# A change to a kernel

A Trainium2 kernel in raw Bass. Each change is traced through the code before it is run; then its result is given, and at the end why.

## The inputs

The reference program's inputs, by name, type and shape:

~~~text
x: float32 [4, 32, 128, 128]
L0_conv_norm1_w: float32 [1]
L0_conv_norm1_b: float32 [1]
L0_conv_Kcw: float32 [1, 32, 32, 17, 2]
L0_conv_Ksw: float32 [32, 1]
L0_conv_Qcw: float32 [1, 32, 32, 17, 2]
L0_conv_Qsw: float32 [32, 1]
L0_conv_Vcw: float32 [1, 32, 32, 17, 2]
L0_conv_Vsw: float32 [32, 1]
L0_conv_Pcw: float32 [32, 1, 64, 33, 2]
L0_conv_Psw: float32 [1, 32]
L0_conv_attn_w: float32 [1]
L0_conv_attn_b: float32 [1]
L0_conv_norm2_w: float32 [1]
L0_conv_norm2_b: float32 [1]
L0_conv_m0cw: float32 [1, 1, 64, 33, 2]
L0_conv_m0sw: float32 [1, 1]
L0_conv_m1cw: float32 [1, 1, 64, 33, 2]
L0_conv_m1sw: float32 [1, 1]
L0_conv_mon_w: float32 [1]
L0_conv_mon_b: float32 [1]
L1_attn_Wq: float32 [128, 128]
L1_attn_Wk: float32 [128, 128]
L1_attn_Wv: float32 [128, 128]
L1_ffn_gate_w: float32 [64, 128]
L1_ffn_gate_b: float32 [64]
L1_ffn_weight1: float32 [64, 129, 512]
L1_ffn_weight2: float32 [64, 513, 128]
~~~

## The kernel

This version passes the check below. Parts that the changes do not touch are left out, as marked.

~~~python
import numpy as np
import concourse.bass as bass
from concourse import mybir
from collections import defaultdict
from contextlib import ExitStack
F32 = mybir.dt.float32
F16 = mybir.dt.float16
BF16 = mybir.dt.bfloat16
ALU = mybir.AluOpType
ACT = mybir.ActivationFunctionType
AX = mybir.AxisListType
B, T, H, W = 4, 32, 128, 128
N = B * T
# ... lines 14 to 29 left out
NT = T
D = W
EX, HID, TOPK = 64, 512, 8
EG = 4
NEG = -1e30
SCALE = float(D) ** -0.5
# ... lines 36 to 41 stand in the diff
    return g * (g + 1)
def attention_plan():
    chunks, first, last = defaultdict(list), {}, {}
    s = left = UB * B
    for b in reversed(range(B)):
        for g in reversed(range(8)):
            due = UB * b + first_unit(g) - 3
# ... lines 49 to 56 left out
                    chunks[s].insert(0, (b, g, t, k))
                    left -= w
            first[b, g] = s
# ... lines 60 to 70 stand in the diff
                want.append((UB * b + first_unit(g + 2), UB * b + first_unit(g + 1) + 2, ("out", b, g, h), None))
    s = min(w[1] for w in want)
    while want:
        able = [w for w in want if w[1] <= s and (w[3] is None or w[3] in made)]
        if able:
            job = min(able)
            want.remove(job)
# ... lines 78 to 82 left out
CONST_LAYOUT = [("ident", 128), ("ones", 128), ("group", 128), ("mask", 128), ("fh", 66), ("fwr", 132), ("fwi", 132),
                ("ih", 128), ("iw", 128)]
def shape_constants():
# ... lines 86 to 89 left out
    c["ident"] = np.eye(128)
# ... lines 91 to 108 left out
        self.eng, self.sem, self.base, self.n = eng, sem, 0, 0
    def later(self, ins):
        self.n += 1
        ins.then_inc(self.sem, 1)
        self.eng.wait_ge(self.sem, self.base + self.n)
def conv_attn_hybrid(nc, io, out):
    with ExitStack() as ctx:
# ... lines 116 to 118 left out
        def sem(name):
            if name not in sems:
                sems[name] = ctx.enter_context(nc.semaphore(name))
            return sems[name]
        CW = sum(w for _, w in CONST_LAYOUT)
        U = sb("U", [128, N, W])
        V = sb("V", [128, 128 * 128])
        A = sb("A", [128, 2 * KX, N])
# ... lines 127 to 129 left out
        ST = sb("ST", [128, N, 6])
        MI = sb("MI", [128, 2128])
        PS = ctx.enter_context(nc.psum_tensor("PS", [128, 8, 512], F32))
# ... lines 133 to 138 left out
        ident, ones = cst["ident"], cst["ones"]
# ... lines 140 to 142 left out
        Af = A[:].rearrange("p k n -> p (k n)")
        Vn = V[:].rearrange("p (n w) -> p n w", w=W)
# ... lines 145 to 163 left out
        Pbt, Mt = (ST[:].rearrange("p n k -> p (n k)")[:, 128 * i:128 * i + 128] for i in range(2))
        rmx = mi(NH)
        lay = mi(8)
        WS = mi(8 * 128).rearrange("p (k n) -> p k n", k=8)
# ... lines 168 to 172 left out
        XET = Uf[:, 5376:9600].rearrange("p (k n) -> p k n", n=N)
# ... lines 174 to 179 left out
        YB = Uf[:, 0:8448].rearrange("p (c b k m) -> p c b k m", c=2, b=B, k=3)
        XR = Af.rearrange("p (c b k m) -> p c b k m", c=2, b=B, k=3)
# ... lines 182 to 184 left out
        WN = MI[:, 4 * KX:6 * KX].rearrange("p (l x) -> p l x", l=2)
        wrow = MI[0:1, 624:880].rearrange("p (l k c) -> p l k c", l=2, c=2)
        AM = Af.rearrange("p (c x n) -> p c x n", c=2, n=N)
        dc_part, image_var, image_rstd, image_diag = WS[:, 2, :], WS[:, 3, :], WS[:, 6, :], WS[:, 7, :]
        MV = WS[:, 0:2, :].rearrange("p k n -> p (k n)")
        root_args = [rc[:, 0:4], istat[:, 2:3], WS[:, 3, :], WS[:, 5, :], image_var, image_var, WS[:, 3, :]]
        XS = Af[:, 0:M]
        WP = V[0:NH, 0:2 * M].rearrange("p (k x c) -> p k x c", k=KY, c=2)
        QKV = V[0:NH, 4224:7488].rearrange("p (w k x c) -> p w k x c", w=3, k=LK, c=2)
        P3 = V[0:NH, 7488:13824].rearrange("p (k m) -> p k m", k=3)
        CR = V[0:NH, 13824:14368]
        CI = V[0:NH, 14368:14912]
        T1 = V[0:NH, 14912:15456]
        T2 = V[0:NH, 15456:16000]
# ... lines 199 to 206 stand in the diff
        ident16, mask16 = (WS[:, 4, 64 * i:64 * i + 64].bitcast(BF16) for i in range(2))
        identh = WS[:, 5, 0:64].bitcast(F16)
        AF = [Af, Z[:].rearrange("p c m -> p (c m)")]
# ... lines 210 to 217 left out
        tka, tkb = AF[1][:, 5360:5488], AF[1][:, 5488:5616]
# ... lines 219 to 223 left out
        WN3 = AF[1][:, 4480:4864].rearrange("p (c h) -> p c h", c=3)
        bmax = AF[1][:, 4864:4880]
        gmx = AF[1][:, 4884:4892].rearrange("p (q k) -> p q k", q=2)
        tkr = AF[1][:, 4896:5024]
        tkn = AF[1][:, 5024:5152]
        gwT = AF[1][:, 5152:5216]
        gwn = AF[1][0:EX, 5216:5344]
        gbs = AF[1][:, 5344:5345]
        top8 = AF[1][:, 5352:5360]
        stf = ST[:].rearrange("p n k -> p (n k)")
        poolT = stf[:, 0:EX * B + 28]
        b2n = AF[1][:, 5616:5744]
        outE = AF[1][:, 5744:6256].rearrange("p (q b o) -> p q b o", q=2, b=2)
        NF2, NTR, NIM = 11, 17, 32
        BY_DVE = {g for g in range(NTR) if g % 8 == 7}
        def rows_by(layer, k):
            by = lambda l, i: "i1_dve" if i % 5 in ((1, 3) if l == 1 else (2,)) else "i1_sc"
            mine = by(layer, k)
            return mine, sum(by(l, i) == mine for l in range(1, layer + 1) for i in range(NIM if l < layer else k + 1))
        NU = UB * B
        jobs, chunks = attention_plan()
        slots = range(min(jobs), max(jobs) + 4)
        row = [jobs[s] for s in slots if s in jobs]
        turn = {j: n for n, j in enumerate(row)}
        chunk_no = {c: n for n, c in enumerate(c for s in slots for c in chunks[s])}
        kind_no = {j: sum(i[0] == j[0] for i in row[:n]) for n, j in enumerate(row)}
        group_no = {(b, g): 8 * b + g for b in range(B) for g in range(8)}
        units = [(b, g, j) for b in range(B) for g in range(8) for j in range(2 * g + 2)]
        def key_tiles(u):
            b, g, j = units[u]
            at, out = 0, []
            for k in (2 * j, 2 * j + 1):
                q = 128 * max(0, k - 4 * g)
                out.append((k, q, at, 512 - q))
                at += 512 - q
            return out
# ... lines 260 to 268 stand in the diff
        MN = AF[1][:, 0:TOK].rearrange("p (t e) -> p t e", e=2 * EX)
        VG = V[:].rearrange("p (c k x) -> p c k x", c=4, k=2)
        W1B = VG[:, :, 0, :].rearrange("p c (e h) -> p c e h", e=EG)
        W2B = VG[:, :, 1, :].rearrange("p c (e k o) -> p c e k o", e=EG, k=4)
        B1T = MI[:, 0:EX * 4].rearrange("p (e k) -> p e k", k=4)
        HB = WS[:, 2, :].rearrange("p (c x) -> p c x", c=2)
        HG = [WS[:, 3, 0:96], WS[:, 6, 0:96]]
        OT = WS[:, 4:6, :].rearrange("p k n -> p (k n)").rearrange("p (b e) -> p b e", b=B)
        HP = [DB[:, 0, :], DB[:, 1, :]]
        RB = [DB[:, 2, 0:D], DB[:, 2, D:2 * D]]
        NG = EX // EG
        def sync_l1(sp):
# ... lines 281 to 283 left out
            for g in range(NG):
# ... lines 285 to 288 left out
                e = slice(EG * g, EG * g + EG)
# ... lines 290 to 292 left out
            for s in range(8):
                sp.wait_ge(sem("fin_ready"), 4 * s + 4)
                for b in range(2 * (s // 4), 2 * (s // 4) + 2):
                    i = T * b + 8 * (s % 4)
                    sp.dma_start(out_nat[:, i:i + 8, :], U[:, i:i + 8, :]).then_inc(sem("out_done"), 16)
# ... lines 298 to 307 stand in the diff
                if n:
                    before = row[n - 1]
                    done = {"kt": "kt_ev", "qp": "ql_ev", "m": "ml_ev", "out": "os_ev"}[before[0]]
                    pe.wait_ge(sem(done), kind_no[before] + 1)
# ... lines 312 to 317 stand in the diff
            def project(job):
# ... lines 319 to 324 stand in the diff
            def turn_maxima(job):
                _, b, g, _ = job
                pe.wait_ge(sem("mr_ready"), group_no[b, g] + 1)
                for t in range(4):
                    mm = pe.matmul(PS[0:1, 7, 128 * t:128 * t + 128], mr[:, g % 2, t:t + 1], ident, start=True, stop=True)
# ... lines 330 to 338 left out
                pe.wait_ge(sem("ql_ev"), 8 * b + g + 1)
# ... lines 340 to 350 left out
            def scores(u, i):
# ... lines 352 to 359 left out
                ks, qs = slice(128 * k, 128 * k + 128), slice(512 * g + q, 512 * g + 512)
# ... lines 361 to 449 left out
            def turn_hidden(g):
# ... lines 451 to 453 left out
                for k in range(4):
                    mm = pe.transpose(PS[:, 2 + g % 2, 128 * k:128 * k + 128], HP[g % 2][:, k:HID:4], ident)
# ... lines 456 to 465 left out
            def turn_result(g):
# ... lines 467 to 469 left out
                pe.transpose(PS[:, 6 + g % 2, 0:128], RB[g % 2], ident).then_inc(sem("rt_mm"), 1)
# ... lines 471 to 480 left out
            for q in range(2):
                mm = pe.transpose(PS[:, 4, 128 * q:128 * q + 128], OT[:, 2 * q:2 * q + 2, :].rearrange("p b e -> p (b e)"), ident)
            mm.then_inc(sem("oe_mm"), 1)
            pe.wait_ge(sem("oe_ready"), 1)
            for g in range(8 * B):
                q, t = g // 16, 2 * (g % 16)
                if g >= 4:
                    pe.wait_ge(sem("fin_ready"), g - 3)
                for j in range(2):
# ... lines 490 to 501 stand in the diff
                    ins = pool.tensor_scalar(x[:, t, :], U[:, n, :], tka[:, n:n + 1], tkb[:, n:n + 1], ALU.mult, ALU.add)
                pool_steps.later(ins)
                pool_steps.later(pool.memset(x[:, :, 0:1], 32.0 * KUP))
                pool.tensor_copy(XHL[b % 2][0][:, 4 * c:4 * c + 4, :], x).then_inc(sem("xh_pool"), 1)
            def add_out(job):
# ... lines 507 to 513 left out
                pool_steps.later(ins)
                u = U[:, NT * b + 4 * g + 2 * h:NT * b + 4 * g + 2 * h + 2, :]
                pool.tensor_tensor(u, u, x, ALU.add).then_inc(sem("or_ready"), 1)
            for s in slots:
                for b in range(B):
                    for c in range(8):
                        if prep_slot(b, c) == s and (b or c % 2):
# ... lines 521 to 533 stand in the diff
            def exponentials(u):
                w = width(u)
                s = PSf[:, 1024 * (u % 2):1024 * (u % 2) + w]
# ... lines 537 to 539 left out
                act.activation(EX32[u % 2][:, 0:w], s, ACT.Exp, scale=SCALE / (QUP * KUP), bias=pb).then_inc(sem("ex_ev"), 1)
                if u >= 3:
                    act.wait_ge(sem("pv_mm"), u - 2)
                act.activation(EHI[u % 3][:, 0:w], s, ACT.Exp, scale=SCALE / (QUP * KUP), bias=pb).then_inc(sem("hi_ev"), 1)
# ... lines 544 to 550 left out
            for s in slots:
# ... lines 552 to 555 left out
                if s in jobs:
                    kind, b, x, y = job = jobs[s]
                    if kind == "kt":
                        act.wait_ge(sem("kt_mm"), kind_no[job] + 1)
                        act.activation(KHL[b % 2][y][:, 1024 * x:1024 * x + 1024], PS[:, 7, :].bitcast(F16), ACT.Copy).then_inc(sem("kt_ev"), 1)
                    elif kind == "qp":
                        act.wait_ge(sem("qp_mm"), kind_no[job] + 1)
                        act.activation(QHL[b % 2][0][:, 512 * x:512 * x + 512], PS[:, 7, :], ACT.Copy, scale=QUP / (AUP * KUP)).then_inc(sem("qh_ev"), 1)
                    elif kind == "m":
                        act.wait_ge(sem("m_mm"), kind_no[job] + 1)
                        act.activation(QHL[b % 2][0][0:1, 512 * x:512 * x + 512], PS[0:1, 7, :], ACT.Copy, scale=-1.0 / (32.0 * KUP)).then_inc(sem("mh_ev"), 1)
# ... lines 567 to 569 left out
                        if n >= 2:
                            act.wait_ge(sem("or_ready"), n - 1)
                        act.activation(OTM[n % 2], PS[:, 7, :].rearrange("p (j d) -> p j d", j=2)[:, :, 0:130], ACT.Copy).then_inc(sem("os_ev"), 1)
# ... lines 573 to 579 stand in the diff
                for j in range(i, i + 4):
                    ins = act.activation(U[:, j, :], U[:, j, :], ACT.Identity, scale=tkr[:, j:j + 1], bias=tkn[:, j:j + 1])
                ins.then_inc(sem("xn_ready1"), 1)
            def gate_exp(q):
                act.wait_ge(sem("gm_ready"), q + 1)
                act.activation(LG[q], LG[q], ACT.Exp, bias=gmx[:, q, 0:1], accum_out=gmx[:, q, 1:2]).then_inc(sem("gexp_ready"), 1)
# ... lines 586 to 614 left out
        def fold_weights(dve, later):
            dve.wait_ge(sem("l1w_in"), 16 * 8)
            later(dve.tensor_copy(w0, WN3[:, :, 0]))
            for i in range(3):
# ... lines 619 to 624 stand in the diff
            dve.tensor_copy(WV[:, 0:128], PS[:, 1, 128:256])
            dve.memset(WV[:, 129:130], 0.0)
            dve.tensor_scalar(WV[:, 128:129], ident[:, 0:1], 1.0 / 32.0, None, ALU.mult)
            dve.tensor_copy(gwT, PS[:, 1, 384:384 + EX])
            dve.tensor_copy(identh, ident)
            dve.tensor_copy(ident16, ident)
# ... lines 631 to 648 stand in the diff
            dve.wait_ge(sem("norm_ready"), 1)
            def normalize(b, c):
                x = stage(b, c).rearrange("p (t d) -> p t d", d=D)
                for t in range(4):
                    n = NT * b + 4 * c + t
                    ins = dve.tensor_scalar(x[:, t, :], U[:, n, :], tka[:, n:n + 1], tkb[:, n:n + 1], ALU.mult, ALU.add)
                later(ins)
                dve.memset(x[:, :, 0:1], 32.0 * KUP).then_inc(sem("xn_dve"), 1)
            def split_low(b, c):
# ... lines 658 to 664 left out
                dve.tensor_tensor(lo, x, hi, ALU.subtract).then_inc(sem("tl_ready"), 1)
# ... lines 666 to 684 left out
            def finish_job(job):
                kind, b, x, y = job
                t = slice(512 * x, 512 * x + 512)
                if kind == "qp":
                    dve.wait_ge(sem("qh_ev"), kind_no[job] + 1)
                    dve.scalar_tensor_tensor(QHL[b % 2][1][:, t], PS[:, 7, :], QUP / (AUP * KUP), QHL[b % 2][0][:, t], ALU.mult, ALU.subtract).then_inc(sem("ql_ev"), 1)
                elif kind == "m":
                    dve.wait_ge(sem("mh_ev"), kind_no[job] + 1)
                    dve.scalar_tensor_tensor(QHL[b % 2][1][0:1, t], PS[0:1, 7, :], -1.0 / (32.0 * KUP), QHL[b % 2][0][0:1, t], ALU.mult, ALU.subtract).then_inc(sem("ml_ev"), 1)
                elif kind == "out":
                    n = kind_no[job]
                    dve.wait_ge(sem("os_ev"), n + 1)
                    dve.reciprocal(rd[:, n % 2, :], OTM[n % 2][:, :, 128]).then_inc(sem("rd_ready"), 1)
            def out_stats(job):
                _, b, g, h = job
                dve.wait_ge(sem("or_ready"), kind_no[job] + 1)
                for n in range(NT * b + 4 * g + 2 * h, NT * b + 4 * g + 2 * h + 2):
                    ins = dve.bn_stats(ST[:, n, :], U[:, n, :])
                return ins
            normalize(0, 0)
            for s in slots:
# ... lines 706 to 713 left out
                for b in range(B):
                    for c in range(8):
                        if prep_slot(b, c) + (1 if b else 0) == s:
                            if b == 0 and c in (2, 4, 6):
                                normalize(0, c)
# ... lines 719 to 727 stand in the diff
                for j in range(i, i + 4):
                    ins = dve.tensor_scalar(U[:, j, :], U[:, j, :], tkr[:, j:j + 1], tkn[:, j:j + 1], ALU.mult, ALU.add)
# ... lines 730 to 739 left out
            def pooled(q):
                return dve.tensor_copy(poolT[:, 0:EX * B].rearrange("p (e b) -> p e b", b=B)[:, :, 2 * q:2 * q + 2],
# ... lines 742 to 755 left out
            dve.memset(poolT[:, EX * B:], 0.0)
            for q in range(2):
                dve.wait_ge(sem("gexp_ready"), q + 1)
                later(dve.reciprocal(gmx[:, q, 2:3], gmx[:, q, 1:2]))
# ... lines 760 to 773 left out
            def take_hidden(g):
# ... lines 775 to 777 left out
                dve.tensor_tensor(HB[:, g % 2, :].rearrange("p (e k b) -> p e k b", e=EG, k=4),
                                  PS[:, 2 + g % 2, :].rearrange("p (k e r b) -> p r e k b", k=4, e=EG, b=B)[:, 0],
                                  B1T[:, EG * g:EG * g + EG, :].unsqueeze(3).broadcast_to([128, EG, 4, B]), ALU.add).then_inc(sem("h_ev"), 1)
# ... lines 781 to 785 left out
            def place_result(g):
                dve.wait_ge(sem("rt_mm"), g + 1)
                dve.tensor_copy(OT[:, :, EG * g:EG * g + EG], PS[:, 6 + g % 2, 0:128].rearrange("p (e r b) -> p r b e", e=EG, b=B)[:, 0]).then_inc(sem("ot_ev"), 1)
# ... lines 789 to 835 left out
        def forward_evacs(eng, layer, mmsem, scale):
# ... lines 837 to 853 left out
        def _(sp):
# ... lines 855 to 857 left out
            sp.dma_start(V[0:NH, 0:2 * M], io["L0_conv_Pcw"].rearrange("n o k x c -> n (o k x c)")).then_inc(sem("w_in"), 16)
# ... lines 859 to 880 left out
            for i in range(4):
                sp.dma_start(V[:, 4096 * i:4096 * (i + 1)], x_img[:, 4096 * i:4096 * (i + 1)]).then_inc(sem("xi_in"), 16)
# ... lines 883 to 914 left out
            for i, n in enumerate("qkv"):
                sp.dma_start(WN3[:, i, :], io[f"L1_attn_W{n}"]).then_inc(sem("l1w_in"), 16)
            sp.dma_start(gwn, io["L1_ffn_gate_w"]).then_inc(sem("l1w_in"), 16)
            for h in range(2):
                sp.dma_start(b2n[EX * h:EX * h + EX], io["L1_ffn_weight2"][:, HID, :]).then_inc(sem("l1w_in"), 16)
            for b2 in range(2):
                sp.dma_start(gbs[EX * b2:EX * b2 + EX], io["L1_ffn_gate_b"].unsqueeze(1)).then_inc(sem("l1w_in"), 16)
# ... lines 922 to 928 left out
        def _(pool):
            pool_steps = Steps(pool, sem("pool_step"))
            pool.wait_ge(sem("src_ready"), NIM // 2)
            pool.wait_ge(sem("src_odd"), NIM // 2)
            for i in range(N):
                ins = pool.tensor_scalar(U[:, i, :], U[:, i, :], WS[:, 4, i:i + 1], WS[:, 5, i:i + 1], ALU.mult, ALU.add)
            ins.then_inc(sem("a_kept"), 1)
            pool.wait_ge(sem("a_kept"), 1)
            for k in range(16):
                pool.wait_ge(sem(f"xr_in{k % 3}"), 16 * (k // 3 + 1))
                u = U[:, 8 * k:8 * k + 8, :]
# ... lines 940 to 952 stand in the diff
            pe.wait_ge(sem("consts_in"), 16)
            def half_forward(layer, k, src, bank_evac):
# ... lines 955 to 970 left out
            def weighted_modes(layer):
# ... lines 972 to 977 left out
                for g in range(NTR):
                    if g >= 4:
                        pe.wait_ge(sem("am_ev"), NTR * (layer - 1) + g - 3)
                    for x in range(2 * g, min(2 * g + 2, KX)):
                        for c in range(2):
                            mm = pe.matmul(PS[:, g % 4, 256 * (x % 2) + 128 * c:256 * (x % 2) + 128 * c + 128], Zk[:, c:c + 2, :, x], ident,
# ... lines 984 to 992 left out
            def plain_modes(layer):
                pe.wait_ge(sem("z_ready"), layer + 1)
                for g in range(NTR):
                    if g >= 4:
                        emptied(pe, "tr_ev", g - 4, layer, NTR)
                    for i in range(4 * g, min(4 * g + 4, 2 * KX)):
                        c, kx = divmod(i, KX)
                        mm = pe.matmul(PS[:, g % 4, 128 * (i % 4):128 * (i % 4) + 128], Zk[:, c:c + 2, :, kx], ident,
# ... lines 1001 to 1003 left out
            def inverse(layer):
# ... lines 1005 to 1028 left out
                    mm.then_inc(sem("i2_mm"), 1)
                rows(0)
                for k in range(NIM):
# ... lines 1032 to 1037 stand in the diff
                for q in range(2):
                    half_forward(0, 2 * c + q, lambda j: XN[:, c % 3, 4 * q + j, :], "f1_ev")
                pe.wait_ge(sem("xsq"), c + 1)
# ... lines 1041 to 1044 left out
            for c, src in enumerate((CR, CI)):
                for k in range(NLC):
                    w = min(128, ML - 128 * k)
                    mm = pe.transpose(PS[0:w, 5, 160 * c + 32 * k:160 * c + 32 * k + 32], src[:, 128 * k:128 * k + w], ident[0:NH, 0:NH])
# ... lines 1049 to 1054 left out
            pe.transpose(PS[:, 7, 0:128], SG[:, 6, :], ident)
            pe.transpose(PS[:, 7, 128:256], SG[:, 7, :], ident).then_inc(sem("once_mm"), 1)
            forward(0, "f2_mm_x")
            pe.wait_ge(sem("once_dve"), MADE["xe"])
            for g in range(9):
                if g >= 3:
                    pe.wait_ge(sem("xet_ev"), g - 2)
                for k in range(4 * g, min(4 * g + 4, 33)):
                    mm = pe.transpose(PS[:, g % 3, 128 * (k % 4):128 * (k % 4) + 128], Uf[:, 128 * k:128 * k + 128], ident)
# ... lines 1064 to 1066 left out
            for c in range(2):
                for k in range(NLC):
                    w = min(128, ML - 128 * k)
                    mm = pe.transpose(PS[0:w, (3, 4, 7)[(5 * c + k) // 4], 128 * ((5 * c + k) % 4):128 * ((5 * c + k) % 4) + 128],
                                      XL[:, c, 128 * k:128 * k + w], ident)
# ... lines 1072 to 1092 left out
            pe.transpose(PS[:, 6, 0:128], SG2, ident).then_inc(sem("once_mm"), 1)
# ... lines 1094 to 1129 left out
            for layer in (1, 2):
                for k in range(32):
                    if layer == 1 and k % 2:
                        pe.wait_ge(sem("src_odd"), k // 2 + 1)
                    else:
                        pe.wait_ge(sem("src_ready"), k // 2 + 1 if layer == 1 else NIM // 2 + k + 1)
# ... lines 1136 to 1142 left out
        def _(act):
            st = Steps(act, sem("act_step"))
            def root():
                root.n += 1
                act.wait_ge(sem("var_ready"), root.n)
                v = root_args[root.n - 1]
                act.activation(v, v, ACT.Sqrt).then_inc(sem("root_ready"), 1)
# ... lines 1150 to 1163 left out
            act.activation(XE, Z[:, 0:2, :], ACT.Copy, scale=float(np.sqrt(2.0))).then_inc(sem("xe_scaled"), 1)
# ... lines 1165 to 1195 left out
            def inverse_evacs(layer):
                for g in range(1, NTR, 2) if layer == 0 else ():
                    act.wait_ge(sem("tr_mm"), layer * NTR + g + 1)
                    act.activation(Af[:, 512 * g:512 * (g + 1)], PS[:, g % 4, :], ACT.Copy).then_inc(sem("tr_ev1"), 1)
# ... lines 1200 to 1203 left out
                for k in range(NIM):
# ... lines 1205 to 1208 left out
                    if layer:
                        if rows_by(layer, k)[0] == "i1_sc":
                            for j in range(4):
                                ins = act.activation(DB[0:66, k % 3, 128 * j:128 * j + 128], PS[0:66, 4 + k % 2, 128 * j:128 * j + 128],
                                                     ACT.Copy, scale=image_rstd[0:66, 4 * k + j:4 * k + j + 1])
# ... lines 1214 to 1219 left out
                if layer == 1:
                    gelu(NIM - 1)
            def gelu(k):
                act.wait_ge(sem("y1_ready"), k + 1)
                v = Vn[:, 4 * k:4 * k + 4, :]
# ... lines 1225 to 1229 left out
            for k in range(1, NIM, 2):
                for i in range(4 * k, 4 * k + 4):
                    ins = act.activation(Vn[:, i, :], U[:, i, :], ACT.Identity, scale=WS[:, 6, i:i + 1], bias=WS[:, 7, i:i + 1])
                ins.then_inc(sem("src_odd"), 1)
            for layer in (1, 2):
                act.wait_ge(sem("a_ready"), layer + 1)
                forward_evacs(act, layer, "f2_mm_m", 1.0)
# ... lines 1237 to 1247 stand in the diff
            st = Steps(dve, sem("dve_step"))
            later = st.later
            dve.wait_ge(sem("w_in"), 16 * (4 + 8 + 10))
            neg, pos = slice(33, 64), slice(31, 0, -1)
# ... lines 1252 to 1263 left out
            WPf = V[0:NH, 0:2 * M].rearrange("p (m c) -> p m c", c=2)
# ... lines 1265 to 1280 left out
            flat = V[0:NH, 4224:7488].rearrange("p (w m c) -> p w m c", w=3, c=2)
# ... lines 1282 to 1306 left out
            dve.tensor_reduce(G8[:, 4:8], m2.rearrange("p (b t) -> p b t", b=B), AX.X, ALU.add).then_inc(sem("once_dve"), 1)
# ... lines 1308 to 1312 left out
            dve.tensor_scalar(rv, rv, EPS, None, ALU.add).then_inc(sem("var_ready"), 1)
            dve.wait_ge(sem("root_ready"), 1)
# ... lines 1315 to 1340 left out
            dve.tensor_scalar(istat[:, 2:3], istat[:, 2:3], EPS, None, ALU.add).then_inc(sem("var_ready"), 1)
            dve.wait_ge(sem("root_ready"), 2)
# ... lines 1343 to 1401 left out
            for b in range(B):
                s = slice(32 * b, 32 * b + 32)
# ... lines 1404 to 1408 left out
            dve.scalar_tensor_tensor(Mt, Pbt, alpha, ident, ALU.mult, ALU.add).then_inc(sem("once_dve"), 1)
            dve.wait_ge(sem("once_mm"), ONCE["mix1"])
            dve.tensor_copy(istat[:, 0:1], PS[:, 7, 0:1]).then_inc(sem("once_dve"), 1)
            def value_sums(r):
                m = slice(MR * r, MR * r + MR)
# ... lines 1414 to 1431 left out
            Um = U[:].rearrange("p n w -> p w n")
# ... lines 1433 to 1436 left out
            def transposed_evacs(layer):
                for g in range(0, NTR, 2):
                    dve.wait_ge(sem("tr_mm"), layer * NTR + g + 1)
                    w = 512 if g < NTR - 1 else 256
                    dve.tensor_copy(Af[:, 512 * g:512 * g + w], PS[:, g % 4, 0:w]).then_inc(sem("tr_ev0"), 1)
            def image_stats(src, k):
# ... lines 1443 to 1451 stand in the diff
                later(dve.tensor_scalar(e, e, 1.0 / 128, None, ALU.mult))
                for i in (1, 4):
                    later(dve.scalar_tensor_tensor(t, s[:, i], 0.5, s[:, i], ALU.mult, ALU.mult))
                    later(dve.tensor_tensor(e, e, t, ALU.add))
# ... lines 1456 to 1460 left out
            for k in range(NIM):
                dve.wait_ge(sem("i2_mm"), k + 1)
                u = U[:, 4 * k:4 * k + 4, :]
                dve.tensor_tensor(u, u, PS[:, 6 + k % 2, :].rearrange("p (n w) -> p n w", w=W), ALU.add).then_inc(sem("i2_ev"), 1)
                if k >= 1:
                    dve.wait_ge(sem("i2_ev"), k)
                    image_stats(U, k - 1)
            dve.wait_ge(sem("i2_ev"), NIM)
            later(image_stats(U, NIM - 1))
            row_moments()
            dve.memset(lay[:, 0:1], 0.0).then_inc(sem("mv_ready"), 1)
            dve.wait_ge(sem("mv_mm"), 1)
            mu, e2, r, v = WS[:, 2, :], WS[:, 1, :], WS[:, 4, :], WS[:, 3, :]
# ... lines 1474 to 1476 left out
            dve.tensor_scalar(v, e2, EPS, None, ALU.add).then_inc(sem("var_ready"), 1)
            dve.wait_ge(sem("root_ready"), 3)
            later(dve.reciprocal(r, v))
            later(dve.tensor_scalar(r, r, PAR["attn_w"], None, ALU.mult))
            later(dve.tensor_tensor(v, r, r, ALU.mult))
            v2, r2, b2 = WS[:, 5, :], WS[:, 6, :], WS[:, 7, :]
            later(dve.tensor_tensor(v2, v, e2, ALU.mult))
            dve.tensor_scalar(v2, v2, EPS, None, ALU.add).then_inc(sem("var_ready"), 1)
            dve.wait_ge(sem("root_ready"), 4)
            later(dve.reciprocal(r2, v2))
# ... lines 1487 to 1501 left out
            for layer in (1, 2):
# ... lines 1503 to 1510 left out
                for x in range(KX):
# ... lines 1512 to 1515 left out
                    else:
                        dve.wait_ge(sem("am_act"), (NTR - len(BY_DVE)) * (layer - 1) + sum(g not in BY_DVE for g in range(x // 2 + 1)))
                    first = dve.scalar_tensor_tensor(AM[:, 0, x, :], t[:, 1], WN[:, layer - 1, x:x + 1], AM[:, 0, x, :], ALU.mult, ALU.add)
                    if x == 0:
                        later(first)
# ... lines 1521 to 1525 left out
                dve.tensor_tensor(image_diag, PS[:, 4, 0:128], ident, ALU.mult).then_inc(sem("dg_ready"), 1)
                dve.wait_ge(sem("once_mm"), ONCE[f"var{layer}"])
                dve.tensor_scalar(image_var, PS[:, 6, 0:128], 2.0 * 128, EPS, ALU.mult, ALU.add).then_inc(sem("var_ready"), 1)
                dve.wait_ge(sem("root_ready"), 4 + layer)
                dve.reciprocal(image_rstd, image_var).then_inc(sem("rs_ready"), 1)
                dve.wait_ge(sem("rs_ready"), layer)
                sw = PAR["m0sw"] if layer == 1 else PAR["m1sw"]
                for k in range(NIM + 1):
                    if k < NIM and rows_by(layer, k)[0] == "i1_dve":
                        dve.wait_ge(sem("i1_mm"), NIM * layer + k + 1)
                        if k >= 3:
                            dve.wait_ge(sem("i2_mm"), NIM * layer + k - 2)
# ... lines 1538 to 1543 left out
                    dve.wait_ge(sem("i2_mm"), NIM * layer + k)
                    v4 = Vn[:, 4 * k - 4:4 * k, :]
                    y = dve.scalar_tensor_tensor(v4, v4, sw, PS[:, 6 + (k - 1) % 2, :].rearrange("p (n w) -> p n w", w=W), ALU.mult, ALU.add)
                    y.then_inc(sem("i2_ev"), 1)
                    if layer == 1:
                        dve.wait_ge(sem("i2_ev"), NIM * layer + k)
                        dve.memset(lay[:, 7:8], 0.0).then_inc(sem("y1_ready"), 1)
# ... lines 1551 to 1556 stand in the diff
            dve.memset(lay[:, 0:1], 0.0).then_inc(sem("mv_ready"), 1)
            dve.wait_ge(sem("mv_mm"), 2)
            later(dve.tensor_copy(mu, PS[:, 0, 0:128]))
            later(dve.tensor_tensor(v, mu, mu, ALU.mult))
            later(dve.tensor_tensor(e2, PS[:, 0, 128:256], v, ALU.subtract))
            dve.tensor_scalar(v, e2, EPS, None, ALU.add).then_inc(sem("var_ready"), 1)
            dve.wait_ge(sem("root_ready"), 7)
            later(dve.reciprocal(v, v))
            later(dve.tensor_scalar(v, v, PAR["mon_w"], None, ALU.mult))
# ... lines 1566 to 1581 stand in the diff
        'L0_conv_Vsw', 'L0_conv_Pcw', 'L0_conv_Psw', 'L0_conv_attn_w', 'L0_conv_attn_b', 'L0_conv_norm2_w', 'L0_conv_norm2_b',
        'L0_conv_m0cw', 'L0_conv_m0sw', 'L0_conv_m1cw', 'L0_conv_m1sw', 'L0_conv_mon_w', 'L0_conv_mon_b', 'L1_attn_Wq',
        'L1_attn_Wk', 'L1_attn_Wv', 'L1_ffn_gate_w', 'L1_ffn_gate_b', 'L1_ffn_weight1', 'L1_ffn_weight2']
def kernel(**inputs):
# ... lines 1586 to 1597 left out
    out = nc.dram_tensor("out_0", (B, T, H, W), F32, kind="ExternalOutput").ap()
# ... lines 1599 to 1601 left out
~~~

## The check

Each version is built for the chip and then run in the instruction-level simulator with its race detector on. The run must end, and the outputs must be finite and agree with the reference within bounds. A version can fail by a data race, a semaphore race, a deadlock, NaN or inf, wrong values, a read of memory that it has not written, or a refusal by the build. The simulator fills memory that was never written with NaN and refuses most reads of bytes that still belong to an earlier tile.

## Change 1, to the kernel above

~~~diff
--- before.py
+++ after.py
@@ -36,6 +36,9 @@
 QUP, KUP = 16.0, 1024.0
 UB = 72
 CHUNK_COLUMNS = 1152
+LAST_IMAGES = 48
+STATS_AT = {1: 3, 2: 60, 3: 132}
+NORM_AT = {1: 20, 2: 70, 3: 142}
 LIFT = 8.0
 AUP = 64.0
 def first_unit(g):
@@ -60,11 +63,11 @@
     want, jobs, made = [], {}, {}
     for b in range(B):
         for a in range(4):
-            ready = UB * (b - 1) + 14 + 6 * a if b else first[0, 0] - 7 + 3 * a
+            ready = UB * (b - 1) + 14 + 6 * a if b > 1 else (first[0, 0] - 7 + 3 * a, 34 + 6 * a)[b]
             for i in range(2):
                 want.append((first[b, 2 * a] - 2, ready, ("kt", b, a, i), None))
             for n in (2 * a, 2 * a + 1):
-                want.append((first[b, n] - 1, ready, ("qp", b, n, 0), ("kt", b, a, 1)))
+                want.append((first[b, n] - 1, max(ready, LAST_IMAGES + 4) if b == 1 else ready, ("qp", b, n, 0), ("kt", b, a, 1)))
         for g in range(8):
             want.append((UB * b + first_unit(g) - 2, last[b, g] + 1, ("m", b, g, 0), ("qp", b, g, 0)))
             for h in range(2):
@@ -199,8 +202,8 @@
         x_nat = io["x"].rearrange("b t h w -> h (b t) w")
         x_img = io["x"].rearrange("b t h w -> (b t) (h w)")
         out_nat = out.rearrange("b t h w -> h (b t) w")
-        sets = [(V, 0), (V, 2048), (V, 4096), (V, 6144), (V, 8192), (V, 10240),
-                (V, 12288), (V, 14336), (Af, 0), (Af, 2048), (Af, 4096), (Af, 6144)]
+        sets = [(Af, 0), (Af, 2048), (V, 0), (V, 2048), (Af, 4096), (Af, 6144),
+                (V, 8192), (V, 10240), (V, 12288), (V, 14336), (V, 4096), (V, 6144)]
         KHL, QHL, XHL = ([[sets[6 * p + 2 * c + i][0][:, sets[6 * p + 2 * c + i][1]:sets[6 * p + 2 * c + i][1] + 2048].bitcast(F16)
                            for i in range(2)] for p in range(2)] for c in range(3))
         XHL = [[x.rearrange("p (t d) -> p t d", d=D) for x in pair] for pair in XHL]
@@ -260,9 +263,17 @@
         def width(u):
             return sum(w for _, _, _, w in key_tiles(u))
         def prep_slot(b, c):
-            return UB * (b - 1) + 3 + 3 * c if b else slots.start + 3 * (c // 2)
+            return UB * (b - 1) + (3, 22)[b == 1] + 3 * c if b else slots.start + 3 * (c // 2)
+        def image_slot(g):
+            return 2 * (g - 7)
+        def by_pool(g):
+            return g >= 8 and g % 2 == 1
+        def by_dve(g):
+            return g in (2, 5)
         def stage(b, c):
-            return Af[:, 512 * c:512 * c + 512] if b == 0 else AF[1][:, 3584:4096]
+            if b == 0 and c < 4:
+                return V[:, 512 * c:512 * c + 512]
+            return AF[1][:, 5744:6256] if b == 0 and c % 2 else AF[1][:, 3584:4096]
         XTS = [DB[:, 0, :], DB[:, 1, :], DB[:, 2, :], stf[:, 0:512]]
         LG = [Af[:, 0:TOK], Af[:, TOK:2 * TOK]]
         LR = [AF[1][:, 0:TOK], V[:, 3 * TOK:4 * TOK]]
@@ -298,10 +309,6 @@
             sp.wait_ge(sem("out_done"), 16 * 4 * B)
         def tensor_l1(pe):
             pe.wait_ge(sem("l1w_in"), 16 * 8)
-            pe.wait_ge(sem("fold_ready"), 1)
-            pe.matmul(PS[:, 1, 0:128], WN3[:, 0, :], WN3[:, 1, :], start=True, stop=True)
-            pe.transpose(PS[:, 1, 128:256], WN3[:, 2, :], ident)
-            pe.transpose(PS[:, 1, 384:384 + EX], gwn, ident[0:EX, 0:EX]).then_inc(sem("wt_mm"), 1)
             pe.wait_ge(sem("wt_ready"), 1)
             def spare_bank(job):
                 n = turn[job]
@@ -312,6 +319,8 @@
             def turn_tokens(job):
                 _, b, a, i = job
                 pe.wait_ge(sem("tl_ready"), 8 * b + 2 * a + 2)
+                if b == 1 and a == i == 0:
+                    pe.wait_ge(sem("x1_ready"), 24)
                 for t in range(8):
                     mm = pe.transpose(PS[:, 7, :].bitcast(F16)[:, 128 * t:128 * t + 128], XHL[b % 2][i][:, 8 * a + t, :], identh)
                 mm.then_inc(sem("kt_mm"), 1)
@@ -319,6 +328,8 @@
                 _, b, n, _ = job
                 t = slice(512 * n, 512 * n + 512)
                 pe.wait_ge(sem("kt_ev"), 8 * b + 2 * (n // 2) + 2)
+                if b == 1 and n == 0:
+                    pe.wait_ge(sem("x1_ready"), NIM)
                 pe.matmul(PS[:, 7, :], AHL[0], KHL[b % 2][0][:, t], start=True, stop=False)
                 pe.matmul(PS[:, 7, :], AHL[0], KHL[b % 2][1][:, t], start=False, stop=False)
                 pe.matmul(PS[:, 7, :], AHL[1], KHL[b % 2][0][:, t], start=False, stop=True).then_inc(sem("qp_mm"), 1)
@@ -490,12 +501,29 @@
                     mm = pe.matmul(PS[:, g % 4, 256 * j:256 * j + 256], LG[q][:, 128 * (t + j):128 * (t + j) + 128],
                                    outE[:, q].rearrange("p b o -> p (b o)"), start=True, stop=True)
                 mm.then_inc(sem("fin_mm"), 1)
+        def add_images(pool, g):
+            if by_dve(g):
+                pool.wait_ge(sem("mn_dve"), sum(by_dve(i) for i in range(g + 1)))
+            elif not by_pool(g):
+                pool.wait_ge(sem("mn_act"), sum(not by_dve(i) and not by_pool(i) for i in range(g + 1)))
+            u = U[:, 4 * g:4 * g + 4, :]
+            pool.tensor_tensor(u, u, Vn[:, 4 * g:4 * g + 4, :], ALU.add).then_inc(sem("x1_ready"), 1)
         def pool_l1(pool, pool_steps):
-            pool.wait_ge(sem("norm_ready"), 1)
+            def last_norm(g):
+                if by_pool(g):
+                    for i in range(4 * g, 4 * g + 4):
+                        ins = pool.tensor_scalar(Vn[:, i, :], Vn[:, i, :], WS[:, 3, i:i + 1], WS[:, 7, i:i + 1], ALU.mult, ALU.add)
+                    pool_steps.later(ins)
+                add_images(pool, g)
             def normalize(b, c):
+                if c == 0 or b == 0 and c == 1:
+                    pool.wait_ge(sem("norm_ready"), b + 1)
                 x = stage(b, c).rearrange("p (t d) -> p t d", d=D)
                 if b:
                     pool.wait_ge(sem("tl_ready"), 8 * b + c)
+                elif c == 7:
+                    pool.wait_ge(sem("tl_ready"), 6)
+                if b >= 2:
                     pool.wait_ge(sem("pv_mm"), UB * (b - 1))
                 for t in range(4):
                     n = NT * b + 4 * c + t
@@ -521,13 +549,19 @@
                             normalize(b, c)
                 if s in jobs and jobs[s][0] == "out":
                     add_out(jobs[s])
+                for g in range(8, NIM):
+                    if image_slot(g) == s:
+                        last_norm(g)
+        def last_norm(act, g):
+            for i in range(4 * g, 4 * g + 4):
+                ins = act.activation(Vn[:, i, :], Vn[:, i, :], ACT.Identity, scale=WS[:, 3, i:i + 1], bias=WS[:, 7, i:i + 1])
+            ins.then_inc(sem("mn_act"), 1)
         def scalar_l1(act):
-            def root8():
-                act.wait_ge(sem("var_ready"), 8 + root8.n)
-                act.activation(WS[:, 1, :], WS[:, 3, :], ACT.Sqrt).then_inc(sem("root_ready"), 1)
-                root8.n += 1
-            root8.n = 0
-            root8()
+            def root_tokens(b):
+                act.wait_ge(sem("var_ready"), 8 + b)
+                n = slice(NT * b, NT * b + NT) if b < B else slice(0, N)
+                act.activation(WS[:, 1, n], WS[:, 6, n], ACT.Sqrt).then_inc(sem("root_ready"), 1)
+            root_tokens(0)
             def cast_high(c):
                 act.wait_ge(sem("xn_dve"), c // 2 + 1)
                 act.activation(XHL[0][0][:, 4 * c:4 * c + 4, :], stage(0, c).rearrange("p (t d) -> p t d", d=D), ACT.Copy).then_inc(sem("xh_act"), 1)
@@ -573,7 +607,13 @@
                 for c in range(2, 8, 2):
                     if prep_slot(0, c) == s:
                         cast_high(c)
-            root8()
+                for g in range(8, NIM):
+                    if image_slot(g) == s and not by_pool(g):
+                        last_norm(act, g)
+                for b in range(1, B):
+                    if NORM_AT[b] == s:
+                        root_tokens(b)
+            root_tokens(B)
             act.wait_ge(sem("coef_ready"), 1)
             def norm_chunk(c):
                 i = NT * (2 * (c // 8) + 1) + 4 * (c % 8)
@@ -619,6 +659,7 @@
                 ins = dve.tensor_scalar(WN3[:, i, :], WN3[:, i, :], w0[:, i:i + 1], None, ALU.subtract)
             ins.then_inc(sem("fold_ready"), 1)
             dve.memset(pb, LIFT * float(np.log(2.0)))
+        def take_weights(dve, later):
             dve.wait_ge(sem("wt_mm"), 1)
             later(dve.tensor_scalar(AHL[0], PS[:, 1, 0:128], AUP, None, ALU.mult))
             dve.scalar_tensor_tensor(AHL[1], PS[:, 1, 0:128], AUP, AHL[0], ALU.mult, ALU.subtract)
@@ -631,18 +672,24 @@
             dve.tensor_copy(mask16, cst["mask"]).then_inc(sem("wt_ready"), 1)
         def vector_l1(dve, st, image_stats, row_moments):
             later = st.later
-            def token_norm(ready):
-                row_moments()
-                m, e, v = WS[:, 0, :], WS[:, 1, :], WS[:, 3, :]
+            def token_variance(n):
+                row_moments(n)
+                m, e, v = WS[:, 0, n], WS[:, 1, n], WS[:, 6, n]
                 later(dve.tensor_tensor(v, m, m, ALU.mult))
                 later(dve.tensor_tensor(v, e, v, ALU.subtract))
                 dve.tensor_scalar(v, v, EPS, None, ALU.add).then_inc(sem("var_ready"), 1)
+            def token_norm(n, ready):
+                m, e = WS[:, 0, n], WS[:, 1, n]
                 dve.wait_ge(sem("root_ready"), ready)
-                later(dve.reciprocal(tkr, e))
-                later(dve.scalar_tensor_tensor(tkn, m, -1.0, tkr, ALU.mult, ALU.mult))
-            token_norm(8)
-            later(dve.tensor_scalar(tka, tkr, KUP, None, ALU.mult))
-            dve.tensor_scalar(tkb, tkn, KUP, None, ALU.mult).then_inc(sem("norm_ready"), 1)
+                later(dve.reciprocal(tkr[:, n], e))
+                later(dve.scalar_tensor_tensor(tkn[:, n], m, -1.0, tkr[:, n], ALU.mult, ALU.mult))
+            def batch_norm(b):
+                n = slice(NT * b, NT * b + NT)
+                token_norm(n, 8 + b)
+                later(dve.tensor_scalar(tka[:, n], tkr[:, n], KUP, None, ALU.mult))
+                dve.tensor_scalar(tkb[:, n], tkn[:, n], KUP, None, ALU.mult).then_inc(sem("norm_ready"), 1)
+            token_variance(slice(0, NT))
+            batch_norm(0)
             tick = lay[:, 0:1]
             later(dve.memset(tick, 0.0))
             dve.memset(tick, 0.0).then_inc(sem("l1_start"), 1)
@@ -719,9 +766,20 @@
                             split_low(b, c)
                 if s - 3 in jobs and jobs[s - 3][0] == "out":
                     ins = out_stats(jobs[s - 3])
+                for b in range(1, B):
+                    if 0 <= s - STATS_AT[b] < 16 and (s - STATS_AT[b]) % (2 if b == 1 else 1) == 0 and (b == 1 or s - STATS_AT[b] < 8):
+                        g = 8 * b + (s - STATS_AT[b]) // (2 if b == 1 else 1)
+                        dve.wait_ge(sem("x1_ready"), g + 1)
+                        image_stats(U, g).then_inc(sem("st_ready"), 1)
+                    if NORM_AT[b] == s:
+                        dve.wait_ge(sem("st_ready"), 8 * b)
+                        token_variance(slice(NT * b, NT * b + NT))
+                    if NORM_AT[b] + 1 == s:
+                        batch_norm(b)
             ins.then_inc(sem("stats_done"), 1)
             dve.wait_ge(sem("stats_done"), 1)
-            token_norm(9)
+            token_variance(slice(0, N))
+            token_norm(slice(0, N), 8 + B)
             dve.memset(lay[:, 2:3], 0.0).then_inc(sem("coef_ready"), 1)
             def norm_chunk(c):
                 i = NT * 2 * (c // 8) + 4 * (c % 8)
@@ -940,13 +998,8 @@
                 pool.tensor_tensor(u, u, AF[1][:, 1024 * (k % 3):1024 * (k % 3 + 1)].rearrange("p (i w) -> p i w", w=W),
                                    ALU.add).then_inc(sem("ax_ready"), 1)
             pool.wait_ge(sem("ax_ready"), 16)
-            for g in range(NIM):
-                if g % 4 == 3:
-                    pool.wait_ge(sem("mn_dve"), g // 4 + 1)
-                else:
-                    pool.wait_ge(sem("mn_act"), 3 * (g // 4) + g % 4 + 1)
-                u = U[:, 4 * g:4 * g + 4, :]
-                pool.tensor_tensor(u, u, Vn[:, 4 * g:4 * g + 4, :], ALU.add).then_inc(sem("x1_ready"), 1)
+            for g in range(8):
+                add_images(pool, g)
             pool_l1(pool, pool_steps)
         @block.tensor
         def _(pe):
@@ -1032,6 +1085,13 @@
                     if k + 1 < NIM:
                         rows(k + 1)
                     columns(k)
+                    if layer == 2 and k == 12:
+                        token_weights()
+            def token_weights():
+                pe.wait_ge(sem("fold_ready"), 1)
+                pe.matmul(PS[:, 1, 0:128], WN3[:, 0, :], WN3[:, 1, :], start=True, stop=True)
+                pe.transpose(PS[:, 1, 128:256], WN3[:, 2, :], ident)
+                pe.transpose(PS[:, 1, 384:384 + EX], gwn, ident[0:EX, 0:EX]).then_inc(sem("wt_mm"), 1)
             A_modes = Af.rearrange("p (c n) -> p c n", n=N)
             for c in range(16):
                 pe.wait_ge(sem(f"xn_in{c % 3}"), 16 * (c // 3 + 1))
@@ -1237,11 +1297,9 @@
                 inverse_evacs(layer)
             root()
             act.wait_ge(sem("fin_coef"), 1)
-            for g in range(NIM):
-                if g % 4 < 3:
-                    for i in range(4 * g, 4 * g + 4):
-                        ins = act.activation(Vn[:, i, :], Vn[:, i, :], ACT.Identity, scale=WS[:, 3, i:i + 1], bias=WS[:, 7, i:i + 1])
-                    ins.then_inc(sem("mn_act"), 1)
+            for g in range(8):
+                if not by_dve(g):
+                    last_norm(act, g)
             scalar_l1(act)
         @block.vector
         def _(dve):
@@ -1443,9 +1501,9 @@
                 for j in range(4):
                     ins = dve.bn_stats(ST[:, 4 * k + j, :], src[:, 4 * k + j, :])
                 return ins
-            def row_moments():
-                s = ST[:].rearrange("p n k -> p k n")
-                t, m, e = WS[:, 2, :], WS[:, 0, :], WS[:, 1, :]
+            def row_moments(n=slice(0, N)):
+                s = ST[:, n, :].rearrange("p n k -> p k n")
+                t, m, e = WS[:, 2, n], WS[:, 0, n], WS[:, 1, n]
                 later(dve.tensor_tensor(m, s[:, 1], s[:, 4], ALU.add))
                 later(dve.tensor_scalar(m, m, 0.5, None, ALU.mult))
                 later(dve.tensor_tensor(e, s[:, 2], s[:, 5], ALU.add))
@@ -1551,6 +1609,11 @@
                     elif k >= 2:
                         dve.wait_ge(sem("i2_ev"), NIM * layer + k - 1)
                         image_stats(Vn, k - 2)
+                    if layer == 2 and k == 6:
+                        dve.wait_ge(sem("a_kept"), 1)
+                        fold_weights(dve, later)
+                    if layer == 2 and k == 18:
+                        take_weights(dve, later)
             dve.wait_ge(sem("i2_ev"), 3 * NIM)
             later(image_stats(Vn, NIM - 1))
             row_moments()
@@ -1566,16 +1629,14 @@
             later(dve.tensor_tensor(b2, mu, v, ALU.mult))
             dve.tensor_scalar(b2, b2, -1.0, PAR["mon_b"], ALU.mult, ALU.add).then_inc(sem("fin_coef"), 1)
             dve.wait_ge(sem("fin_coef"), 1)
-            dve.wait_ge(sem("a_kept"), 1)
-            fold_weights(dve, later)
-            for g in range(NIM + 5):
-                if g < NIM and g % 4 == 3:
+            for g in range(8):
+                if by_dve(g):
                     for i in range(4 * g, 4 * g + 4):
                         ins = dve.tensor_scalar(Vn[:, i, :], Vn[:, i, :], WS[:, 3, i:i + 1], WS[:, 7, i:i + 1], ALU.mult, ALU.add)
                     ins.then_inc(sem("mn_dve"), 1)
-                if g >= 5:
-                    dve.wait_ge(sem("x1_ready"), g - 4)
-                    ins = image_stats(U, g - 5)
+            for g in range(8):
+                dve.wait_ge(sem("x1_ready"), g + 1)
+                ins = image_stats(U, g)
             later(ins)
             vector_l1(dve, st, image_stats, row_moments)
 _INS = ['x', 'L0_conv_norm1_w', 'L0_conv_norm1_b', 'L0_conv_Kcw', 'L0_conv_Ksw', 'L0_conv_Qcw', 'L0_conv_Qsw', 'L0_conv_Vcw',
~~~

### Trace

1. Hunks in order.
- Constants: LAST_IMAGES, STATS_AT, NORM_AT.
- Plan: batch 1 `kt` becomes ready at 34+6a, `qp` at 52 or later.
- `sets` is permuted: batches 0/2 take K and X in Af and Q in V 0..4095; batches 1/3 take V 4096..16383.
- `prep_slot`, `image_slot`, `by_pool`, `by_dve` and new `stage` places.
- PE: the weight matmuls leave `tensor_l1`; two `x1_ready` waits are added.
- Pool: `add_images`, `last_norm`, changed waits in `normalize`.
- ACT: `last_norm`, `root_tokens(b)`.
- DVE: `take_weights` is split off; variance and norm run per batch; image statistics run inside the slots.
- Inverse of layer 2: fold at k=6, PE bank 1 at k=12, take at k=18.
- Only images 0..7 are normalized up front.

2. Does the image count match? Up front ACT does g=0,1,3,4,6,7 and DVE does 2 and 5. Pool waits `mn_act` 1,2, then `mn_dve` 1, then `mn_act` 3,4, `mn_dve` 2, `mn_act` 5,6. For g=8 the sum is 7, g=10 gives 8, and g=30 gives 18. ACT issues even g from slot 2 to slot 46 in that order, on a strict FIFO queue. Odd g belongs to Pool, with `pool_steps.later(ins)` before the add. All 32 increments of `x1_ready` come from Pool in order.

3. Are the coefficients WS 3 and WS 7 visible to Pool and still intact at slot 48? ACT waits `fin_coef`; Pool has met `mn_act` 1 before its first own norm, so the order is transitive. The token variance moved from `WS[:, 3, :]` to `WS[:, 6, n]`, which keeps the coefficients. `HG`, also in WS 3, belongs to the expert phase.

4. WS 6 held `image_rstd`. Its readers feed the layer 2 inverse, and DVE waits `i2_ev` 96 before going on. WS 0..2 are sliced by batch in `row_moments(n)`, with matching shapes.

5. Semaphore values for roots. Seven `root()` calls come first. `root_tokens(0)` waits `var_ready` 8, batches 1..3 wait 9, 10, 11, and `root_tokens(B)` waits 12. DVE raises `var_ready` once per `token_variance` and waits `root_ready` 8+b, finally `8 + B` = 12. The counts agree.

6. Batch 1 by slots. Image 8 is added at slot 2 and its statistics come at slot 3; image 15 at 16, statistics at 17. At slot 20 DVE waits `st_ready` 8 and makes the variance; at 21 it makes the norm. Pool normalizes at 22 after `norm_ready` 2. Batch 2: statistics 60..67 on images added by slot 32, norm 70/71, preparation from 75. Batch 3: 132..139, 142/143, from 147. `st_ready` reaches 16 and 24 as required.

7. Could ACT at slot 20, waiting `var_ready` 9, block what DVE needs? `root_tokens` comes at the end of ACT's slot body, after its job and exponentials. The new DVE statistics need Pool's slot 16 at the latest. Nothing printed makes DVE at slot 20 need ACT's slot 21. No cycle appears.

8. Stage buffers. c=0..3 lie at V 0..2047, over images 0..3. DVE has waited `x1_ready` 8; Pool waits `norm_ready` 1, which DVE raises after that, before c=1. ACT later writes `QHL[0][0]` there: qp n fills float32 columns 256n..256n+255, lying in stage n//2. `project` waits `kt_ev` 2*(n//2)+2, and `turn_tokens` waits `tl_ready` 2a+2. For n=7, stage 3 is finished when `tl_ready` is 8. The overlap closes.

9. c=5 and c=7 share 5744:6256; Pool waits `tl_ready` 6 before c=7, so split 5 is done. c=4 and c=6 share 3584:4096 on DVE. The region 5744:6256 also holds `outE`, which serves the final expert product.

10. V against images still pending. XHL[1] is V 4096..8191, images 8..15, finished by slot 16; Pool added them, and DVE waited `x1_ready` 16 for the statistics of g=15. KHL[1] is V 8192..12287, images 16..23; PE waits `x1_ready` 24 before the first batch 1 `kt`, and ACT writes only after `kt_mm`. QHL[1] is V 12288..16383, images 24..31, behind `pe.wait_ge(sem("x1_ready"), NIM)` at n=0. Is n=0 the first qp? `min(able)` sorts by deadline and g order, with all ready values 52, so it is.

11. Deadlines: one batch holds 67584 score columns, about 59 slots at 1152. Batch 1 is due from 69 backwards, and its first chunk is near slot 61. qp ready at 52 leaves room; kt at 34 follows `tl_ready` 10 at DVE slot 26.

12. Removed `pv_mm` wait for b=1: its value was 0, so nothing is lost. For b=2 the wait is 72, which frees XHL[0] from batch 0; b=3 waits 144.

13. Af at the start: KHL[0] and XHL[0] take 0..8191 of 8448. Layer 2 reads of Af by PE precede `i2_mm`, which DVE met before `fin_coef` and hence before any `norm_ready` or `xn_dve`.

14. Weights inside layer 2. Inverse rows use banks 4/5 and columns 6/7; bank 1 was last used by the mode transposes, whose evacuation feeds the inverse. PE at k=12 waits `fold_ready`; DVE at k=6 needs only `i2_mm` 70. DVE at k=18 waits `wt_mm`; PE needs no DVE result from iteration 18 to reach k=12. `ident16` and `identh` overwrite WS 4 and 5, which Pool reads; `a_kept` is met at k=6. The final norm's printed lines use only WS 1, 2, 3 and 7.

15. Hidden lines: places of `AHL` and `WV`, the waits ahead of the `l1w_in` loads, and the waits of `sync_l1` before expert weights enter V. With batch 3 now in V 4096..16383, an early prefetch there would race, but its wait is not printed.

16. U and ST: `out_stats` writes a batch's ST rows after its attention, long after its norm; `add_out` touches other images than `add_images` in flight.

17. Weighing: the printed counts, regions and orders all close. The riskiest new access is ACT's write of QHL[1] over images 24..31, closed by the `x1_ready` NIM wait. Unseen prefetch waits remain the main doubt. The forecast is a pass.

Verdict before the run: it passes the check (chance of passing: 73 in 100).

### Result

The version passed the check. It also gave the right result on a Trainium2 chip.

## Why change 1 passed

A near version failed with a data race:

~~~text
RaceCondition: Single-core race (core 0)
WRITE(V) without proper synchronization with prior op READ(V) which is Pool instruction #332, but this WRITE is only synchronized with Pool instructions through #331.
Prior Instruction I-977 :  PL TensorTensor wait:S[mn_act]>=18 out=[dt.float32@U_set+15360:[[16384, 128], [1, 512]]] in=[dt.float32@U_set+15360:[[16384, 128], [1, 512]], dt.float32@V_set+15360:[[16384, 128], [1, 512]]] op=AluOpType.add  update:S[x1_ready]++1
[cut]
~~~

From that version to this one:

~~~diff
--- before.py
+++ after.py
@@ -320,4 +320,6 @@
                 _, b, a, i = job
                 pe.wait_ge(sem("tl_ready"), 8 * b + 2 * a + 2)
+                if b == 1 and a == i == 0:
+                    pe.wait_ge(sem("x1_ready"), 24)
                 for t in range(8):
                     mm = pe.transpose(PS[:, 7, :].bitcast(F16)[:, 128 * t:128 * t + 128], XHL[b % 2][i][:, 8 * a + t, :], identh)
@@ -327,4 +329,6 @@
                 t = slice(512 * n, 512 * n + 512)
                 pe.wait_ge(sem("kt_ev"), 8 * b + 2 * (n // 2) + 2)
+                if b == 1 and n == 0:
+                    pe.wait_ge(sem("x1_ready"), NIM)
                 pe.matmul(PS[:, 7, :], AHL[0], KHL[b % 2][0][:, t], start=True, stop=False)
                 pe.matmul(PS[:, 7, :], AHL[0], KHL[b % 2][1][:, t], start=False, stop=False)
~~~

The riskiest place is the reuse of V by batch 1's queries. `sets` puts `QHL[1][0]` at V 12288..14335 and `QHL[1][1]` at V 14336..16383, where image groups 24..31 still wait for Pool's add. The plan puts `qp` at slot 52 or later, and group 31 is added at slot 48, but slot numbers order nothing between engines.

What keeps it right is `pe.wait_ge(sem("x1_ready"), NIM)` before projection n = 0 of batch 1. Pool raises `x1_ready` once per group, so 32 means that all its reads of the images in V are done. Later projections follow on PE, ACT waits `qp_mm`, and DVE waits `qh_ev`, so both writers inherit the order.

The near version lacked this wait. The message's read is `V_set+15360`, 512 columns, `mn_act` >= 18: group 30. Those columns lie in `QHL[1][1]`, so the cut writer is likely DVE's `scalar_tensor_tensor` for n = 4 or 5 (15360..15615 or 15616..15871). It was ordered with Pool only through #331, and the add is #332.

The rule comes from the message and the code: a write must be ordered after the last pending read. The Trainium skill's architecture page agrees that engines synchronize only through semaphores.

The trace in hindsight. Step 10 decided it: it ties `QHL[1]` to the `x1_ready` wait at n = 0.
False steps:
- 17, "ACT's write of QHL[1] over images 24..31": ACT writes only `QHL[1][0]`, groups 24..27; DVE writes `QHL[1][1]`, groups 28..31, where the message lies.
- 11, "due from 69 backwards": 69 is the due slot of g = 0; the reversed loop starts at g = 7, due 72+56-3 = 125.
- 14, "needs only i2_mm 70": DVE at k = 6 also waits `i2_ev` 69, `a_kept` 1 and `l1w_in` 128. In the same step, "use only WS 1, 2, 3 and 7" leaves out WS 0, which the printed `row_moments()` call writes; WS 4 and 5 are still not touched by those lines.

Step 11's planner lines and step 15's prefetch waits were left out; the run met no race there, and the chip's result was right.

To carry over. When a change moves a buffer onto memory whose old contents are still being read during the new phase, find for every writer, the low half as well as the high, the semaphore wait that covers the last old read; a later slot in the plan is not an order between engines.
